# A change to a kernel

A Trainium2 kernel in Tile for eight cores. Each change is traced through the code before it is run; then its result is given, and at the end why.

## The inputs

From the reference program:

~~~python
kernel_name = 'mk_conv_attn_hybrid_d2_conv_nchw512_r2_9337fd'
~~~

The reference program's inputs, by name, type and shape, before any split over the cores:

~~~text
x: bfloat16 [4, 256, 32, 32]
L0_conv_gn_weight: bfloat16 [256]
L0_conv_gn_bias: bfloat16 [256]
L0_conv_qkv_w: bfloat16 [768, 256]
L0_conv_qkv_b: bfloat16 [768]
L0_conv_out_w: bfloat16 [256, 256]
L0_conv_out_b: bfloat16 [256]
L1_attn_qW1: bfloat16 [256, 256]
L1_attn_qW2: bfloat16 [256, 256]
L1_attn_kW1: bfloat16 [256, 256]
L1_attn_kW2: bfloat16 [256, 256]
L1_attn_vW1: bfloat16 [256, 256]
L1_attn_vW2: bfloat16 [256, 256]
L1_attn_aWq: bfloat16 [256, 256]
L1_attn_aWk: bfloat16 [256, 256]
L1_attn_aWv: bfloat16 [256, 256]
L1_attn_Wout: bfloat16 [256, 256]
L1_ffn_gate_w: bfloat16 [256, 8]
L1_ffn_w1: bfloat16 [8, 256, 1024]
L1_ffn_b1: bfloat16 [8, 1024]
L1_ffn_w2: bfloat16 [8, 1024, 256]
L1_ffn_b2: bfloat16 [8, 256]
L1_ffn_ln_g: bfloat16 [256]
L1_ffn_ln_b: bfloat16 [256]
~~~

## The kernel

This version passes the check below.

~~~python
from contextlib import ExitStack
import numpy as np
import concourse.bass as bass
import concourse.tile as tile
from concourse import mybir
from concourse.replica_groups import get_cc_xor_peer_info, get_hbm_peer
BF = mybir.dt.bfloat16
FH = mybir.dt.float16
F32 = mybir.dt.float32
AF = mybir.ActivationFunctionType
OP = mybir.AluOpType
AX = mybir.AxisListType
PE_ENG = mybir.EngineType.PE
POOL = mybir.EngineType.Pool
ACT_ENG = mybir.EngineType.Activation
DVE_ENG = mybir.EngineType.DVE
SP_ENG = mybir.EngineType.SP
def input_shard_spec():
    return {"x": (("core_a", "core_b"), None, None, None)}
def kernel(tc, ins, outs):
    nc = tc.nc
    out = outs[0]
    half = nc.partition_id() % 2
    const = tc.sbuf_pool(name="const", bufs=1)
    with (
        const as cp,
        tc.sbuf_pool(name="work", bufs=2) as wk,
    ):
        ps_stack = ExitStack()
        psb = ps_stack.enter_context(tc.psum_pool(name="psb", bufs=2))
        pss = ps_stack.enter_context(tc.psum_pool(name="pss", bufs=4))
        ph_stack = ExitStack()
        cc_stack = ExitStack()
        ph = ph_stack.enter_context(tc.sbuf_pool(name="phase1", bufs=1))
        every = cp.tile([128, 2, 2, 8, 256], BF, name="every")
        q2_own = cp.tile([128, 2, 512], FH, name="q2_own")
        q2_peer = cp.tile([128, 2, 512], FH, name="q2_peer")
        op_own = cp.tile([128, 4, 256], FH, name="op_own")
        op_peer = cp.tile([128, 4, 256], FH, name="op_peer")
        ALL = {PE_ENG, ACT_ENG, DVE_ENG, POOL}
        ch = lambda a: slice(a * 128, (a + 1) * 128)
        x_sb = ph.tile([128, 2, 1024], BF, name="x_sb")
        xv = ins["x"][:, :, :, :].rearrange("b (c p) h w -> p (b c) (h w)", p=128)
        nc.sync.dma_start(out=x_sb[:, 0, :], in_=xv[:, 0, :])
        nc.scalar.dma_start(out=x_sb[:, 1, :], in_=xv[:, 1, :])
        gm = np.kron(np.eye(16, dtype=np.float16), np.full((8, 8), 0.125, np.float16))
        ca = np.concatenate([np.eye(128, dtype=np.float16), gm, np.tile(np.arange(8, dtype=np.float16), (128, 1))], 1)
        ca_d = nc.inline_tensor(ca, name="ca_d")
        consta = cp.tile([128, 264], FH, name="consta")
        nc.scalar.dma_start(out=consta[:], in_=ca_d[:, :])
        id_h = consta[:, 0:128]
        vec = cp.tile([128, 128], BF, name="vec")
        nc.vector.memset(vec[:], 0.0)
        vecb = cp.tile([128, 128], BF, name="vecb")
        nc.vector.memset(vecb[:], 0.0)
        dz = cp.tile([128, 512], BF, name="dz")
        nc.vector.memset(dz[:], 0.0)
        ldq = ExitStack()
        ldq.enter_context(tc.manual_schedule(engines={POOL, SP_ENG}))
        row = lambda k: ins[k][:].rearrange("(a p) -> a p", p=128)
        nc.gpsimd.dma_start(out=vec[0:2, :], in_=row("L0_conv_gn_weight"))
        nc.gpsimd.dma_start(out=vec[2:4, :], in_=row("L0_conv_gn_bias"))
        nc.gpsimd.dma_start(out=vec[4:10, :], in_=row("L0_conv_qkv_b"))
        qkvw = ph.tile([128, 6, 256], BF, name="qkvw")
        nc.sync.dma_start(out=qkvw[:], in_=ins["L0_conv_qkv_w"][:, :].rearrange("(a p) c -> p a c", p=128))
        nc.gpsimd.dma_start(out=vecb[10:12, :], in_=row("L1_ffn_ln_g"))
        nc.gpsimd.dma_start(out=vecb[12:14, :], in_=row("L1_ffn_ln_b"))
        ob_row = cp.tile([1, 256], BF, name="ob_row")
        nc.gpsimd.dma_start(out=ob_row[:], in_=ins["L0_conv_out_b"][:].rearrange("(o c) -> o c", o=1))
        wo = ph.tile([128, 2, 256], BF, name="wo")
        mat = lambda k: ins[k][:, :].rearrange("(a p) c -> p a c", p=128)
        nc.sync.dma_start(out=wo[:], in_=mat("L0_conv_out_w"))
        x_own = ph.tile([128, 2, 512], BF, name="x_own")
        for z in range(2):
            nc.sync.dma_start(out=x_own[:, :, z * 256:(z + 1) * 256], in_=xv[:, :, bass.ds(half * 256 + z * 512, 256)])
        W = {}
        for k in ["aWq", "aWk", "qW2", "aWv", "Wout", "vW2", "qW1", "kW1", "vW1", "kW2"]:
            W[k] = ph.tile([128, 2, 256], BF, name="w_" + k)
            nc.sync.dma_start(out=W[k][:], in_=mat("L1_attn_" + k))
        gate = cp.tile([128, 2, 8], BF, name="gate")
        nc.sync.dma_start(out=gate[:], in_=mat("L1_ffn_gate_w"))
        cb = np.concatenate([np.triu(np.ones((128, 128), np.float16)), np.tile(np.arange(1, 1025, dtype=np.float16), (128, 1))], 1)
        cb_d = nc.inline_tensor(cb, name="cb_d")
        constb = cp.tile([128, 1152], FH, name="constb")
        nc.sync.dma_start(out=vecb[16:32, :], in_=ins["L1_ffn_b2"][:, :].rearrange("e (a p) -> (e a) p", p=128))
        nc.sync.dma_start(out=vecb[32:96, :], in_=ins["L1_ffn_b1"][:, :].rearrange("e (a p) -> (e a) p", p=128))
        nc.sync.dma_start(out=constb[:], in_=cb_d[:, :])
        tri = constb[:, 0:128]
        iota = constb[:, 128:1152]
        w1 = cp.tile([128, 8, 2, 1024], BF, name="w1")
        w2 = cp.tile([128, 8, 8, 256], BF, name="w2")
        for e in range(8):
            nc.sync.dma_start(out=w1[:, e], in_=ins["L1_ffn_w1"][e].rearrange("(a p) f -> p a f", p=128))
            nc.sync.dma_start(out=w2[:, e], in_=ins["L1_ffn_w2"][e].rearrange("(a p) f -> p a f", p=128))
        ldq.close()
        one_b = cp.tile([1, 1], BF, name="one_b")
        nc.gpsimd.memset(one_b[:], 1.0)
        one_h = cp.tile([128, 128], FH, name="one_h")
        nc.gpsimd.memset(one_h[:], 1.0)
        nh4 = cp.tile([128, 2, 2], F32, name="nh4")
        nc.gpsimd.memset(nh4[:], -0.5)
        nhalf = cp.tile([128, 2], F32, name="nhalf")
        nc.gpsimd.memset(nhalf[:], -0.5)
        cc = cc_stack.enter_context(tc.collective(
            replica_groups=[list(range(8))],
            shared_outs=[q2_peer[:], op_peer[:], every[:]],
            sems=11,
        ))
        def to_peer(dst, src, sem):
            for arm in tc.SwitchCoreId([POOL]):
                pi = get_hbm_peer(arm.pa)
                cc.remote_dma(dst, src, remote_sem=cc.sems[sem], pid=pi.peer_pid, routing_id=pi.peer_routing_id, dma_engine_mask=pi.peer_dma_mask)
        def evict(eng, o, i):
            if eng == "v":
                nc.vector.tensor_copy(out=o, in_=i)
            else:
                nc.scalar.copy(out=o, in_=i)
        def warm(n, cols=512):
            p = pss.tile([128, 512], F32, name="warm", tag="s")
            for _ in range(n):
                nc.tensor.matmul(p[:, 0:cols], dz[:, 0:128], dz[:, 0:cols], start=True, stop=True)
        def transpose_mat(src, name, eng="v"):
            dst = ph.tile([128, 2, 256], BF, name=name)
            p = pss.tile([128, 2, 256], BF, name="tp", tag="s")
            for a in range(2):
                for b in range(2):
                    nc.tensor.transpose(p[:, b, ch(a)], src[:, a, ch(b)], id_b[:])
            evict(eng, dst[:], p[:])
            return dst
        def mm256(lhs, rhs, name, eng="a", dt=FH):
            dst = ph.tile([128, 2, 256], dt, name=name)
            p = pss.tile([128, 2, 256], F32, name="mp", tag="s")
            for a in range(2):
                for k in range(2):
                    nc.tensor.matmul(p[:, a, :], lhs(k, a), rhs(k), start=(k == 0), stop=(k == 1))
            evict(eng, dst[:], p[:])
            return dst
        man = ExitStack()
        man.enter_context(tc.manual_schedule(engines=ALL))
        warm(8)
        mv = cp.tile([128, 2, 2], F32, name="mv")
        bst = cp.tile([128, 2, 6], F32, name="bst")
        dz1 = cp.tile([128, 1], F32, name="dz1")
        nc.vector.memset(dz1[:], 0.0)
        junk = ph.tile([128, 1024], FH, name="junk")
        s2 = cp.tile([128, 2], F32, name="s2")
        nc.scalar.activation(dz1[:], dz1[:], AF.Exp)
        nc.scalar.activation(junk[:, 0:512], x_sb[:, 1, 0:512], AF.Identity, accum_out=s2[:, 0:1])
        nc.scalar.activation(junk[:, 0:512], x_sb[:, 1, 0:512], AF.Square, accum_out=s2[:, 1:2])
        mw = cp.tile([128, 2], F32, name="mw")
        bsw = cp.tile([128, 6], F32, name="bsw")
        id_b = cp.tile([128, 128], BF, name="id_b")
        grp = cp.tile([128, 128], F32, name="grp")
        e_iota = cp.tile([128, 8], F32, name="e_iota")
        for h in range(2):
            nc.vector.bn_stats(out=bst[:, h, :], in_=x_sb[:, 0, h * 512:(h + 1) * 512])
        nc.vector.bn_aggr(out=mv[:, 0, :], in_=bst[:].rearrange("p a b -> p (a b)"))
        nc.vector.bn_stats(out=bsw[:], in_=x_sb[:, 1, 512:1024])
        nc.vector.scalar_tensor_tensor(out=mv[:, 0, 1:2], in0=mv[:, 0, 0:1], scalar=mv[:, 0, 0:1], in1=mv[:, 0, 1:2], op0=OP.mult, op1=OP.add)
        nc.vector.bn_aggr(out=mw[:], in_=bsw[:])
        nc.vector.tensor_copy(out=grp[:], in_=consta[:, 128:256])
        nc.vector.scalar_tensor_tensor(out=mw[:, 1:2], in0=mw[:, 0:1], scalar=mw[:, 0:1], in1=mw[:, 1:2], op0=OP.mult, op1=OP.add)
        nc.vector.tensor_scalar(out=mv[:, 1, :], in0=s2[:], scalar1=1.0 / 1024, scalar2=None, op0=OP.mult)
        nc.vector.scalar_tensor_tensor(out=mv[:, 1, :], in0=mw[:], scalar=0.5, in1=mv[:, 1, :], op0=OP.mult, op1=OP.add)
        nc.gpsimd.tensor_copy(out=id_b[:], in_=id_h[:])
        nc.gpsimd.tensor_copy(out=e_iota[:], in_=consta[:, 256:264])
        M = mm256(lambda k, a: qkvw[:, k, ch(a)], lambda k: qkvw[:, 2 + k, :], "M", "a")
        vp = pss.tile([128, 128], BF, name="vp", tag="s")
        nc.tensor.transpose(vp[:], vec[:], id_b[:])
        vT = cp.tile([128, 16], F32, name="vT")
        vTb = cp.tile([128, 16], BF, name="vTb")
        gp = pss.tile([128, 2, 2], F32, name="gp", tag="s")
        nc.tensor.matmul(gp[:].rearrange("p a b -> p (a b)"), grp[:], mv[:].rearrange("p a b -> p (a b)"), start=True, stop=True)
        warm(3)
        gs = cp.tile([128, 2, 2], F32, name="gs")
        gv = cp.tile([128, 2], F32, name="gv")
        nc.vector.tensor_copy(out=gs[:], in_=gp[:])
        nc.vector.tensor_tensor(out=gv[:], in0=gs[:, :, 0], in1=gs[:, :, 0], op=OP.mult)
        nc.vector.scalar_tensor_tensor(out=gv[:], in0=gs[:, :, 1], scalar=1e-5, in1=gv[:], op0=OP.add, op1=OP.subtract)
        nc.gpsimd.tensor_tensor(out=gv[:], in0=gv[:], in1=nhalf[:], op=OP.pow)
        nc.vector.tensor_copy(out=vT[:], in_=vp[:, 0:16])
        nc.vector.tensor_copy(out=vTb[:], in_=vp[:, 0:16])
        wkb_p = pss.tile([128, 2], F32, name="wkb_p", tag="s")
        for a in range(2):
            for k in range(2):
                nc.tensor.matmul(wkb_p[:, a:a + 1], qkvw[:, 2 + k, ch(a)], vTb[:, 4 + k:5 + k], start=(k == 0), stop=(k == 1))
        wkb = cp.tile([128, 2], F32, name="wkb")
        nc.scalar.mul(wkb[:], wkb_p[:], 0.0625)
        gsc = cp.tile([128, 2], F32, name="gsc")
        gbi = cp.tile([128, 2], F32, name="gbi")
        nc.vector.tensor_tensor(out=gsc[:], in0=gv[:], in1=vT[:, 0:2], op=OP.mult)
        nc.vector.tensor_tensor(out=gbi[:], in0=gs[:, :, 0], in1=gsc[:], op=OP.mult)
        nc.vector.tensor_tensor(out=gbi[:], in0=vT[:, 2:4], in1=gbi[:], op=OP.subtract)
        xn = ph.tile([128, 2, 1024], FH, name="xn")
        xo = ph.tile([128, 2, 512], FH, name="xo")
        for c in range(2):
            nc.vector.tensor_scalar(out=xo[:, c, :], in0=x_own[:, c, :], scalar1=gsc[:, c:c + 1], scalar2=gbi[:, c:c + 1], op0=OP.mult, op1=OP.add)
        for c in range(2):
            nc.vector.tensor_scalar(out=xn[:, c, :], in0=x_sb[:, c, :], scalar1=gsc[:, c:c + 1], scalar2=gbi[:, c:c + 1], op0=OP.mult, op1=OP.add)
        woT = transpose_mat(wo, "woT", "a")
        warm(2)
        WVO = mm256(lambda k, a: qkvw[:, 4 + k, ch(a)], lambda k: woT[:, k, :], "WVO", "a")
        qm = ph.tile([128, 2, 512], FH, name="qm")
        for a in range(2):
            p = pss.tile([128, 512], F32, name="qp", tag="s")
            for k in range(2):
                nc.tensor.matmul(p[:], M[:, k, ch(a)], xo[:, k, :], start=(k == 0), stop=(k == 1))
            nc.scalar.activation(qm[:, a, :], p[:], AF.Identity, bias=wkb[:, a:a + 1], scale=0.0625)
        aqT = transpose_mat(W["aWq"], "aqT", "a")
        V = ph.tile([128, 8, 256], FH, name="V")
        def Vmm(j, eng):
            p = pss.tile([128, 2, 256], F32, name="vpp", tag="s")
            for i in range(2):
                for k in range(2):
                    nc.tensor.matmul(p[:, i, :], xn[:, k, ch(2 * j + i)], WVO[:, k, :], start=(k == 0), stop=(k == 1))
            evict(eng, V[:, 2 * j:2 * j + 2, :], p[:])
        xT = ph.tile([128, 4, 256], F32, name="xT")
        xTh = ph.tile([128, 4, 256], FH, name="xTh")
        ob = ph.tile([128, 256], F32, name="ob")
        obr = ph.tile([1, 256], FH, name="obr")
        def ob_row_mm():
            p = pss.tile([1, 256], F32, name="ob_p", tag="s")
            for k in range(2):
                nc.tensor.matmul(p[:], vTb[:, 8 + k:9 + k], woT[:, k, :], start=(k == 0), stop=False)
            nc.tensor.matmul(p[:], one_b[:], ob_row[:], start=False, stop=True)
            nc.scalar.copy(out=obr[:], in_=p[:])
        def ob_mm():
            p = pss.tile([128, 256], F32, name="obb", tag="s")
            nc.tensor.matmul(p[:], one_h[0:1, :], obr[:], start=True, stop=True)
            nc.scalar.copy(out=ob[:], in_=p[:])
        def xT_mm():
            p = pss.tile([128, 4, 256], FH, name="xtp", tag="s")
            for i in range(4):
                for c in range(2):
                    nc.tensor.transpose(p[:, i, ch(c)], xo[:, c, ch(i)], id_h[:])
            nc.scalar.copy(out=xTh[:], in_=p[:])
            for i in range(4):
                nc.gpsimd.tensor_tensor(out=xT[:, i, :], in0=xTh[:, i, :], in1=ob[:], op=OP.add)
        t = ph.tile([128, 4, 256], F32, name="t")
        Ps, Zs, PTs, ms = {}, {}, {}, {}
        def S(i):
            sp = psb.tile([128, 1024], F32, name="sp", tag="b")
            for h in range(2):
                for k in range(2):
                    nc.tensor.matmul(sp[:, h * 512:(h + 1) * 512], qm[:, k, ch(i)], xn[:, k, h * 512:(h + 1) * 512], start=(k == 0), stop=(k == 1))
            nm = wk.tile([128, 1], F32, name="nm")
            nc.vector.tensor_reduce(out=nm[:], in_=sp[:], axis=AX.X, op=OP.max, negate=True)
            Ps[i] = (sp, nm)
        def E(i):
            sp, nm = Ps[i]
            P = ph.tile([128, 1024], FH, name="P", bufs=3)
            Z = wk.tile([128, 1], F32, name="Z", bufs=4)
            nc.scalar.activation(P[:], sp[:], AF.Exp, bias=nm[:], accum_out=Z[:])
            Ps[i], Zs[i] = P, Z
        def T(i):
            p = pss.tile([128, 8, 128], FH, name="ptp", tag="s")
            PT = ph.tile([128, 8, 128], FH, name="PT", bufs=2)
            for j in range(8):
                nc.tensor.transpose(p[:, j, :], Ps[i][:, ch(j)], id_h[:])
            nc.vector.tensor_copy(out=PT[:, 0:4], in_=p[:, 0:4])
            nc.scalar.copy(out=PT[:, 4:8], in_=p[:, 4:8])
            PTs[i] = PT
        def O(i):
            op = pss.tile([128, 256], F32, name="op", tag="s")
            for j in range(8):
                nc.tensor.matmul(op[:], PTs[i][:, j, :], V[:, j, :], start=(j == 0), stop=(j == 7))
            rz = wk.tile([128, 1], F32, name="rz")
            nc.vector.reciprocal(out=rz[:], in_=Zs[i][:])
            nc.vector.scalar_tensor_tensor(out=t[:, i, :], in0=op[:], scalar=rz[:], in1=xT[:, i, :], op0=OP.mult, op1=OP.add)
            s6 = wk.tile([128, 6], F32, name="s6a")
            m2 = wk.tile([128, 2], F32, name="m2a", bufs=4)
            nc.vector.bn_stats(out=s6[:], in_=t[:, i, :])
            nc.vector.bn_aggr(out=m2[:], in_=s6[:])
            r = wk.tile([128, 1], F32, name="ra", bufs=4)
            nc.vector.tensor_scalar(out=r[:], in0=m2[:, 1:2], scalar1=1e-5, scalar2=None, op0=OP.add)
            nc.gpsimd.tensor_tensor(out=r[:], in0=r[:], in1=nhalf[:, 0:1], op=OP.pow)
            ms[i] = (m2, r)
        xl = ph.tile([128, 2, 512], FH, name="xl")
        xts = {}
        def L(i):
            m2, r = ms[i]
            xt = wk.tile([128, 256], FH, name="xt")
            nc.vector.tensor_scalar(out=xt[:], in0=t[:, i, :], scalar1=m2[:, 0:1], scalar2=r[:], op0=OP.subtract, op1=OP.mult)
            xts[i] = xt
        def X(i):
            xp = pss.tile([128, 2, 128], FH, name="xp", tag="s")
            for c in range(2):
                nc.tensor.transpose(xp[:, c, :], xts[i][:, ch(c)], id_h[:])
            nc.scalar.copy(out=xl[:, :, ch(i)], in_=xp[:])
        W1h = {}
        for k in ("qW1", "kW1", "vW1"):
            W1h[k] = ph.tile([128, 2, 256], BF, name="h_" + k)
            nc.gpsimd.tensor_scalar(out=W1h[k][:], in0=W[k][:], scalar1=0.5, scalar2=None, op0=OP.mult)
        S(0)
        ob_row_mm()
        akT = transpose_mat(W["aWk"], "akT", "a")
        E(0)
        Vmm(0, "v")
        S(1)
        ob_mm()
        E(1)
        xT_mm()
        Vmm(1, "v")
        Vmm(2, "v")
        T(0)
        S(2)
        Vmm(3, "a")
        E(2)
        R = mm256(lambda k, a: aqT[:, k, ch(a)], lambda k: akT[:, k, :], "R")
        O(0)
        T(1)
        S(3)
        E(3)
        q2T = transpose_mat(W["qW2"], "q2T", "a")
        avT = transpose_mat(W["aWv"], "avT", "a")
        L(0)
        O(1)
        X(0)
        T(2)
        QR = mm256(lambda k, a: q2T[:, k, ch(a)], lambda k: R[:, k, :], "QR")
        AO = mm256(lambda k, a: avT[:, k, ch(a)], lambda k: W["Wout"][:, k, :], "AO")
        L(1)
        O(2)
        X(1)
        T(3)
        v2T = transpose_mat(W["vW2"], "v2T", "a")
        vbp = pss.tile([128, 128], BF, name="vbp", tag="s")
        nc.tensor.transpose(vbp[:], vecb[:], id_b[:])
        vTB = cp.tile([128, 128], F32, name="vTB")
        nc.scalar.copy(out=vTB[:], in_=vbp[:])
        gatef = cp.tile([128, 2, 8], FH, name="gatef")
        for c in range(2):
            nc.gpsimd.tensor_scalar(out=gatef[:, c, :], in0=gate[:, c, :], scalar1=vTB[:, 10 + c:11 + c], scalar2=None, op0=OP.mult)
        bb = cp.tile([128, 2, 128], BF, name="bb")
        for c in range(2):
            nc.gpsimd.tensor_copy(out=bb[:, c, :], in_=vTB[:, 12 + c:13 + c].to_broadcast([128, 128]))
        L(2)
        O(3)
        X(2)
        hs = {k: ph.tile([128, 2, 512], FH, name="hh_" + k) for k in ("qW1", "kW1", "vW1")}
        def silu_mm(k, h):
            sl = slice(h * 256, (h + 1) * 256)
            p = pss.tile([128, 2, 256], F32, name="hp", tag="s")
            for a in range(2):
                for c in range(2):
                    nc.tensor.matmul(p[:, a, :], W1h[k][:, c, ch(a)], xl[:, c, sl], start=(c == 0), stop=(c == 1))
            th = ph.tile([128, 2, 256], F32, name="th", bufs=2)
            nc.scalar.activation(th[:], p[:], AF.Tanh)
            nc.vector.scalar_tensor_tensor(out=hs[k][:, :, sl], in0=th[:], scalar=1.0, in1=p[:], op0=OP.add, op1=OP.mult)
        def q_mm(h):
            sl = slice(h * 256, (h + 1) * 256)
            p = pss.tile([128, 2, 256], F32, name="qqp", tag="s")
            for a in range(2):
                n = 0
                for src, wt in ((xl, R), (hs["qW1"], QR)):
                    for k in range(2):
                        nc.tensor.matmul(p[:, a, :], wt[:, k, ch(a)], src[:, k, sl], start=(n == 0), stop=(n == 3))
                        n += 1
            nc.scalar.copy(out=q2_own[:, :, sl], in_=p[:])
        k_own = ph.tile([128, 2, 512], FH, name="k_own")
        v_own = ph.tile([128, 4, 256], FH, name="v_own")
        def k_mm(h):
            sl = slice(h * 256, (h + 1) * 256)
            p = pss.tile([128, 2, 256], F32, name="kp", tag="s")
            for a in range(2):
                for k in range(2):
                    nc.tensor.matmul(p[:, a, :], W["kW2"][:, k, ch(a)], hs["kW1"][:, k, sl], start=(k == 0), stop=(k == 1))
            nc.vector.tensor_tensor(out=k_own[:, :, sl], in0=p[:], in1=xl[:, :, sl], op=OP.add)
        def v_mm():
            p = ps2.tile([128, 4, 256], F32, name="vv", tag="b")
            for i in range(4):
                n = 0
                for src, wt in ((xl, AO), (hs["vW1"], VAO)):
                    for k in range(2):
                        nc.tensor.matmul(p[:, i, :], src[:, k, ch(i)], wt[:, k, :], start=(n == 0), stop=(n == 3))
                        n += 1
            nc.vector.tensor_copy(out=v_own[:, 0:2, :], in_=p[:, 0:2, :])
            nc.scalar.copy(out=v_own[:, 2:4, :], in_=p[:, 2:4, :])
        silu_mm("qW1", 0)
        L(3)
        silu_mm("kW1", 0)
        VAO = mm256(lambda k, a: v2T[:, k, ch(a)], lambda k: AO[:, k, :], "VAO")
        X(3)
        q_mm(0)
        silu_mm("qW1", 1)
        k_mm(0)
        silu_mm("kW1", 1)
        q_mm(1)
        to_peer(q2_peer[:], q2_own[:], 0)
        silu_mm("vW1", 0)
        k_mm(1)
        silu_mm("vW1", 1)
        gc_p = pss.tile([128, 8], F32, name="gc_p", tag="s")
        for k in range(2):
            nc.tensor.matmul(gc_p[:], bb[:, k, :], gate[:, k, :], start=(k == 0), stop=(k == 1))
        gc = cp.tile([128, 8], F32, name="gc")
        nc.scalar.copy(out=gc[:], in_=gc_p[:])
        gn_p = pss.tile([128, 8], F32, name="gn_p", tag="s")
        for k in range(2):
            nc.tensor.matmul(gn_p[:], one_h[:], gatef[:, k, :], start=(k == 0), stop=(k == 1))
        gn_sum = cp.tile([128, 8], F32, name="gn_sum")
        nc.scalar.mul(gn_sum[:], gn_p[:], -1.0 / 256)
        gatec = cp.tile([128, 2, 8], FH, name="gatec")
        nc.gpsimd.tensor_tensor(out=gatec[:], in0=gatef[:], in1=gn_sum[:].rearrange("p (o e) -> p o e", o=1).to_broadcast([128, 2, 8]), op=OP.add)
        ps_stack.close()
        ps2 = ps_stack.enter_context(tc.psum_pool(name="ps2", bufs=4, reuse_waits="tile"))
        P1 = ph.tile([128, 4, 1024], FH, name="P1")
        vs = ph.tile([128, 4, 256], FH, name="vs")
        sps = {}
        def s1_own(j):
            sps[j] = ps2.tile([128, 1024], F32, name="sp1", tag="b")
            for k in range(2):
                nc.tensor.matmul(sps[j][:, 0:512], k_own[:, k, ch(j)], q2_own[:, k, :], start=(k == 0), stop=(k == 1))
        def s1_peer(j):
            p = sps[j]
            for k in range(2):
                nc.tensor.matmul(p[:, 512:1024], k_own[:, k, ch(j)], q2_peer[:, k, :], start=(k == 0), stop=(k == 1))
            nm = wk.tile([128, 1], F32, name="nm1")
            nc.vector.tensor_reduce(out=nm[:], in_=p[:], axis=AX.X, op=OP.max, negate=True)
            Z = wk.tile([128, 1], F32, name="Z1", bufs=4)
            nc.scalar.activation(P1[:, j, :], p[:], AF.Exp, bias=nm[:], accum_out=Z[:])
            return Z
        def vscale(j, Z):
            nc.vector.reciprocal(out=Z[:], in_=Z[:])
            nc.vector.tensor_scalar(out=vs[:, j, :], in0=v_own[:, j, :], scalar1=Z[:], scalar2=None, op0=OP.mult)
        og = {}
        def oj(w, j):
            if j == 0 and w == 0:
                for i in range(2):
                    og[0, i] = ps2.tile([128, 2, 256], F32, name="og0", tag="b")
                    if i == 0:
                        for _ in range(3):
                            nc.tensor.matmul(og[0, 0][:], dz[:, 0:128], dz[:], start=True, stop=True)
            if j == 0 and w == 1:
                og[1] = ps2.tile([128, 4, 256], F32, name="og1", tag="b")
            for i in range(4):
                q = 512 * (1 - w) + i * 128
                o = og[1][:, i, :] if w else og[0, i // 2][:, i % 2, :]
                nc.tensor.matmul(o, P1[:, j, q:q + 128], vs[:, j, :], start=(j == 0 and i % 2 == 0), stop=(w == 0 and j == 3), skip_group_check=True)
        s1_own(0)
        cc.wait_inc(cc.sems[0], 16, acquire=[q2_peer[:]])
        z0 = s1_peer(0)
        s1_own(1)
        z1 = s1_peer(1)
        s1_own(2)
        z2 = s1_peer(2)
        v_mm()
        vscale(0, z0)
        s1_own(3)
        z3 = s1_peer(3)
        oj(0, 0)
        vscale(1, z1)
        oj(1, 0)
        oj(0, 1)
        vscale(2, z2)
        oj(0, 2)
        vscale(3, z3)
        oj(0, 3)
        for i in range(2):
            h = slice(2 * i, 2 * i + 2)
            evict("v", op_own[:, 2 * i, :], og[0, i][:, 0, :])
            evict("a", op_own[:, 2 * i + 1, :], og[0, i][:, 1, :])
            to_peer(op_peer[:, h, :], op_own[:, h, :], 1 + i)
        for j in range(1, 4):
            oj(1, j)
        un = cp.tile([128, 4, 256], FH, name="un")
        th2 = cp.tile([128, 4, 256], FH, name="th2")
        nb = cp.tile([128, 4], F32, name="nb")
        t2 = cp.tile([128, 4, 256], F32, name="t2")
        s6b = cp.tile([128, 4, 6], F32, name="s6b")
        m2b = cp.tile([128, 4, 2], F32, name="m2b")
        rb = cp.tile([128, 4, 2], F32, name="rb")
        res = cp.tile([128, 4, 256], FH, name="res")
        l = cp.tile([128, 4, 8], F32, name="l")
        m8 = cp.tile([128, 4, 8], F32, name="m8")
        mi = cp.tile([128, 4, 8], mybir.dt.uint32, name="mi")
        eq = cp.tile([128, 4, 2, 8], FH, name="eq")
        sel = cp.tile([128, 4, 8], FH, name="sel")
        lp = {}
        def ID(pr):
            for i in (2 * pr, 2 * pr + 1):
                nc.tensor.matmul(og[1][:, i, :], id_h[:], op_peer[:, i, :], start=False, stop=True, skip_group_check=True)
        def A(pr):
            cs = (2 * pr, 2 * pr + 1)
            for q, i in enumerate(cs):
                nc.vector.tensor_tensor(out=t2[:, i, :], in0=og[1][:, i, :], in1=t[:, i, :], op=OP.add)
            ps = slice(2 * pr, 2 * pr + 2)
            for i in cs:
                nc.scalar.copy(out=th2[:, i, :], in_=t2[:, i, :])
            for i in cs:
                nc.vector.bn_stats(out=s6b[:, i, :], in_=t2[:, i, :])
            for i in cs:
                nc.vector.bn_aggr(out=m2b[:, i, :], in_=s6b[:, i, :])
            nc.vector.tensor_scalar(out=rb[:, ps, 0], in0=m2b[:, ps, 1], scalar1=1.0 + 1e-5, scalar2=1e-10, op0=OP.mult, op1=OP.add)
            nc.gpsimd.tensor_tensor(out=rb[:, ps, 0], in0=rb[:, ps, 0], in1=nhalf[:], op=OP.pow)
        xu = cp.tile([128, 4, 2, 128], FH, name="xu")
        def U(pr):
            xp = ps2.tile([128, 2, 2, 128], FH, name="xp2", tag="b")
            for q in range(2):
                for c in range(2):
                    nc.tensor.transpose(xp[:, q, c, :], th2[:, 2 * pr + q, ch(c)], id_h[:])
            nc.scalar.copy(out=xu[:, 2 * pr:2 * pr + 2], in_=xp[:])
        def G(pr):
            lp[pr] = ps2.tile([128, 2, 8], F32, name="lp", tag="b")
            for q in range(2):
                for k in range(2):
                    nc.tensor.matmul(lp[pr][:, q, :], xu[:, 2 * pr + q, k, :], gatec[:, k, :], start=(k == 0), stop=(k == 1))
        def N(pr):
            ps = slice(2 * pr, 2 * pr + 2)
            nc.vector.scalar_tensor_tensor(out=nb[:, ps], in0=m2b[:, ps, 0], scalar=-1.0, in1=rb[:, ps, 0], op0=OP.mult, op1=OP.mult)
            for i in (2 * pr, 2 * pr + 1):
                nc.scalar.activation(un[:, i, :], t2[:, i, :], AF.Identity, scale=rb[:, i, 0:1], bias=nb[:, i:i + 1])
        ex = cp.tile([128, 4, 8], F32, name="ex")
        ew = cp.tile([128, 2, 4], F32, name="ew")
        b48 = lambda ap: ap.to_broadcast([128, 4, 8])
        def gate_w1():
            nc.vector.tensor_tensor(out=ex[:], in0=l[:], in1=b48(m8[:, :, 0:1]), op=OP.subtract)
            nc.vector.tensor_tensor(out=ew[:, 1, :], in0=m8[:, :, 1], in1=m8[:, :, 0], op=OP.subtract)
            nc.scalar.activation(ex[:], ex[:], AF.Exp)
            nc.scalar.activation(ew[:, 1, :], ew[:, 1, :], AF.Exp)
            nc.scalar.activation(dz1[:], dz1[:], AF.Gelu)
        def RT(pr):
            cs = (2 * pr, 2 * pr + 1)
            ps = slice(2 * pr, 2 * pr + 2)
            nc.vector.tensor_tensor(out=l[:, ps, :], in0=lp[pr][:], in1=rb[:, ps, 0:1].to_broadcast([128, 2, 8]), op=OP.mult)
            nc.vector.tensor_tensor(out=l[:, ps, :], in0=l[:, ps, :], in1=gc[:].rearrange("p (o e) -> p o e", o=1).to_broadcast([128, 2, 8]), op=OP.add)
            for i in cs:
                nc.vector.max(out=m8[:, i, :], in_=l[:, i, :])
            for i in cs:
                nc.vector.max_index(out=mi[:, i, :], in_max=m8[:, i, :], in_values=l[:, i, :])
            for k in range(2):
                nc.vector.tensor_tensor(out=eq[:, ps, k, :], in0=e_iota[:].rearrange("p (o e) -> p o e", o=1).to_broadcast([128, 2, 8]), in1=mi[:, ps, k:k + 1].to_broadcast([128, 2, 8]), op=OP.is_equal)
            nc.vector.tensor_tensor(out=sel[:, ps, :], in0=eq[:, ps, 0, :], in1=eq[:, ps, 1, :], op=OP.add)
        cc.wait_inc(cc.sems[1], 16, acquire=[op_peer[:, 0:2, :]])
        ID(0)
        A(0)
        cc.wait_inc(cc.sems[2], 16, acquire=[op_peer[:, 2:4, :]])
        ID(1)
        U(0)
        G(0)
        A(1)
        U(1)
        G(1)
        N(0)
        RT(0)
        N(1)
        RT(1)
        wm = ps2.tile([128, 512], F32, name="wm", tag="b")
        for _ in range(4):
            nc.tensor.matmul(wm[:], dz[:, 0:128], dz[:], start=True, stop=True)
        ps_stack.close()
        psf = ps_stack.enter_context(tc.psum_pool(name="psf", bufs=2, reuse_waits="tile"))
        ph_stack.close()
        ffn = ph_stack.enter_context(tc.sbuf_pool(name="ffn", bufs=1, reuse_waits="tile"))
        rkp = psf.tile([128, 5, 8], F32, name="rkp", tag="x")
        ybuf = ffn.tile([128, 2, 1536], BF, name="ybuf")
        ytmps = []
        for b in range(2):
            yt = ffn.tile([128, 2, 512], BF, name="ytmp%d" % b)
            nc.gpsimd.memset(yt[:], 0.0)
            ytmps.append(yt)
        for i in (4, 0, 1, 2, 3):
            for j in range(min(i + 1, 4)):
                nc.tensor.matmul(rkp[:, i, :], tri[:] if j == i else one_h[:], sel[:, j, :], start=(j == 0), stop=(j == min(i, 3)))
        cnt_i = cp.tile([1, 8], mybir.dt.int32, name="cnt_i")
        nc.vector.tensor_scalar(out=cnt_i[:], in0=rkp[0:1, 4, :], scalar1=1.0, scalar2=None, op0=OP.max)
        gate_w1()
        rk = cp.tile([128, 4, 8], F32, name="rk")
        nc.vector.tensor_tensor(out=rk[:], in0=rkp[:, 0:4, :], in1=sel[:], op=OP.mult)
        reg = {}
        _, counts = nc.values_load_multi_w_load_instructions(
            cnt_i[:], engines=(DVE_ENG, PE_ENG, ACT_ENG), min_val=1, max_val=512,
            skip_runtime_bounds_check_because="an expert's count is clamped to 1 and its tokens are at most 512",
        )
        for k, en in (("dve", nc.vector), ("pe", nc.tensor), ("act", nc.scalar)):
            for g in range(2):
                rs = [en.shape_register(4 * g + q) for q in range(4)]
                en.move_shape(rs, [[(1, counts[4 * g + q]), (1, 1), (1, 1), (1, 1)] for q in range(4)])
                for q in range(4):
                    reg[k, 4 * g + q] = rs[q]
        Zg = cp.tile([128, 4], F32, name="Zg")
        wh = cp.tile([128, 2, 4], F32, name="wh")
        def gate_w2():
            nc.vector.memset(ew[:, 0, :], 1.0)
            nc.vector.tensor_reduce(out=Zg[:], in_=ex[:], axis=AX.X, op=OP.add)
            nc.vector.reciprocal(out=Zg[:], in_=Zg[:])
            nc.vector.tensor_tensor(out=wh[:], in0=ew[:], in1=Zg[:].rearrange("p (o i) -> p o i", o=1).to_broadcast([128, 2, 4]), op=OP.mult)
        st = cp.tile([128, 8], F32, name="st")
        st2 = cp.tile([128, 8], F32, name="st2")
        st_i = cp.tile([1, 8], mybir.dt.int32, name="st_i")
        gsl = cp.tile([128, 4, 8], F32, name="gsl")
        AB = cp.tile([128, 2, 4], F32, name="AB")
        gtm = cp.tile([128, 2, 4, 8], F32, name="gtm")
        svs = []
        def starts():
            nc.vector.memset(st[:, 0:1], 0.0)
            nc.vector.tensor_copy(out=st[:, 1:8], in_=rkp[:, 4, 0:7])
            for d, x0, x1 in ((1, st, st2), (2, st2, st), (4, st, st2)):
                nc.vector.tensor_copy(out=x1[:, 0:d], in_=x0[:, 0:d])
                nc.vector.tensor_tensor(out=x1[:, d:8], in0=x0[:, d:8], in1=x0[:, 0:8 - d], op=OP.add)
            nc.vector.tensor_copy(out=st_i[:], in_=st2[0:1, :])
            _, sv = nc.values_load_multi_w_load_instructions(
                st_i[:], engines=(POOL, DVE_ENG), min_val=0, max_val=1024,
                skip_runtime_bounds_check_because="the experts' slots are 1024 in all",
            )
            svs.extend(sv)
            nc.vector.tensor_tensor(out=gsl[:], in0=rkp[:, 0:4, :], in1=b48(st2[:].rearrange("p (o e) -> p o e", o=1)), op=OP.add)
            for k in range(2):
                nc.vector.tensor_tensor(out=gtm[:, k], in0=gsl[:], in1=eq[:, :, k, :], op=OP.mult)
            nc.vector.tensor_reduce(out=AB[:].rearrange("p k i -> p (k i)"), in_=gtm[:].rearrange("p k i e -> p (k i) e"), axis=AX.X, op=OP.add)
        Pes, xss, hs2, xps = {}, {}, {}, {}
        def onehot(e):
            dve = reg["dve", e]
            Pe = ffn.tile([128, 4, 512], BF, name="Pe", bufs=3)
            for i in range(4):
                nc.vector.tensor_scalar(out=Pe[:, i, :].shape_from_register(dve), in0=iota[:, 0:512].shape_from_register(dve), scalar1=rk[:, i, e:e + 1], scalar2=None, op0=OP.is_equal)
            Pes[e] = Pe
        def dispatch(e, tag="x"):
            pe = reg["pe", e]
            for c in range(2):
                xsp = psf.tile([128, 512], F32, name="xsp", tag=tag)
                for i in range(4):
                    nc.tensor.matmul(xsp[:].shape_from_register(pe), un[:, i, ch(c)], Pes[e][:, i, :].shape_from_register(pe), start=(i == 0), stop=(i == 3))
                xps[e, c] = xsp
        def xs_evict(e, engs="va"):
            xs = ffn.tile([128, 2, 512], BF, name="xs", bufs=3)
            for c in range(2):
                r = reg[{"v": "dve", "a": "act"}[engs[c]], e]
                o, i = xs[:, c, :].shape_from_register(r), xps[e, c][:].shape_from_register(r)
                if engs[c] == "v":
                    nc.vector.tensor_scalar(out=o, in0=i, scalar1=vTB[:, 10 + c:11 + c], scalar2=vTB[:, 12 + c:13 + c], op0=OP.mult, op1=OP.add)
                else:
                    nc.scalar.activation(o, i, AF.Identity, scale=vTB[:, 10 + c:11 + c], bias=vTB[:, 12 + c:13 + c])
            xss[e] = xs
        def up(e, f):
            pe, act = reg["pe", e], reg["act", e]
            if f == 0:
                hs2[e] = ffn.tile([128, 8, 512], BF, name="h", bufs=2)
            p = psf.tile([128, 512], F32, name="hpp", tag="h", bufs=3)
            for k in range(2):
                nc.tensor.matmul(p[:].shape_from_register(pe), w1[:, e, k, ch(f)], xss[e][:, k, :].shape_from_register(pe), start=(k == 0), stop=(k == 1))
            nc.scalar.activation(hs2[e][:, f, :].shape_from_register(act), p[:].shape_from_register(act), AF.Gelu, bias=vTB[:, 32 + e * 8 + f:33 + e * 8 + f])
        yps = {}
        def down(e, c, f):
            pe = reg["pe", e]
            if f == 0:
                yps[e, c] = psf.tile([128, 512], F32, name="yp", tag="y")
            nc.tensor.matmul(yps[e, c][:].shape_from_register(pe), w2[:, e, f, ch(c)], hs2[e][:, f, :].shape_from_register(pe), start=(f == 0), stop=(f == 7))
        def y_out(e, c):
            dve, last = reg["dve", e], e == 7
            if last and c:
                act = reg["act", e]
                nc.scalar.activation(ytmps[1][:, 1, :].shape_from_register(act), yps[7, 1][:].shape_from_register(act), AF.Identity, bias=vTB[:, 31:32])
                return
            nc.vector.tensor_scalar(out=ytmps[e % 2][:, c, :].shape_from_register(dve), in0=yps[e, c][:].shape_from_register(dve), scalar1=vTB[:, 16 + 2 * e + c:17 + 2 * e + c], scalar2=None, op0=OP.add)
            if last:
                nc.vector.tensor_copy(out=ybuf[:, c, bass.ds(svs[e], 512)], in_=ytmps[e % 2][:, c, :])
            elif c:
                nc.gpsimd.tensor_copy(out=ybuf[:, :, bass.ds(svs[e], 512)], in_=ytmps[e % 2][:])
        PAB = ffn.tile([128, 2, 2, 1024], FH, name="PAB")
        PS = ffn.tile([128, 4, 1024], FH, name="PS")
        PT = ffn.tile([128, 8, 512], FH, name="PTs")
        def slot_mats(i):
            for k in range(2):
                nc.vector.tensor_scalar(out=PAB[:, k, i % 2, :], in0=iota[:], scalar1=AB[:, k, i:i + 1], scalar2=wh[:, k, i:i + 1], op0=OP.is_equal, op1=OP.mult)
            nc.vector.tensor_tensor(out=PS[:, i, :], in0=PAB[:, 0, i % 2, :], in1=PAB[:, 1, i % 2, :], op=OP.add)
        def slot_T(b):
            p = psf.tile([128, 512], FH, name="ptp2", tag="fin", bufs=1)
            for i in range(4):
                nc.tensor.transpose(p[:, ch(i)], PS[:, i, ch(b)], id_h[:])
            evict("va"[b % 2], PT[:, b, :], p[:])
        def residual(i):
            if i == 0:
                nc.vector.tensor_scalar(out=rb[:, :, 1], in0=m2b[:, :, 1], scalar1=1e-5, scalar2=None, op0=OP.add)
                nc.gpsimd.tensor_tensor(out=rb[:, :, 1], in0=rb[:, :, 1], in1=nh4[:].rearrange("p a b -> p (a b)"), op=OP.pow)
            rr = wk.tile([128, 2], F32, name="rr")
            nc.gpsimd.tensor_tensor(out=rr[:, 0:1], in0=m2b[:, i, 0:1], in1=rb[:, i, 1:2], op=OP.mult)
            nc.gpsimd.tensor_scalar(out=rr[:, 1:2], in0=rb[:, i, 1:2], scalar1=1.0, scalar2=None, op0=OP.add)
            nc.gpsimd.tensor_scalar(out=res[:, i, :], in0=t2[:, i, :], scalar1=rr[:, 1:2], scalar2=rr[:, 0:1], op0=OP.mult, op1=OP.subtract)
        onehot(0)
        dispatch(0)
        onehot(1)
        dispatch(1, "y")
        xs_evict(0, "av")
        xs_evict(1, "vv")
        onehot(2)
        for f in range(3):
            up(0, f)
        dispatch(2)
        xs_evict(2, "vv")
        for f in range(3, 8):
            up(0, f)
        starts()
        onehot(3)
        gate_w2()
        for e in range(7):
            for f in range(8):
                up(e + 1, f)
                if e and e + 2 < 8:
                    if f == 1:
                        dispatch(e + 2)
                    if f == 3:
                        xs_evict(e + 2)
                        if e + 3 < 8:
                            onehot(e + 3)
                if f >= 2:
                    for c in range(2):
                        down(e, c, f - 2)
                if f in (2, 5) and e >= 4:
                    slot_T(3 * (e - 4) + (f == 5))
            for f in range(6, 8):
                for c in range(2):
                    down(e, c, f)
            for c in range(2):
                y_out(e, c)
            if e < 4:
                slot_mats(e)
                residual(e)
            if e in (4, 5):
                slot_T(3 * (e - 4) + 2)
        for c in range(2):
            for f in range(8):
                down(7, c, f)
            y_out(7, c)
        ysl = ffn.tile([128, 2, 8, 128], BF, name="ysl")
        def y_T(c, engs):
            for b in range(2):
                p = psf.tile([128, 4, 128], BF, name="ytp", tag="h", bufs=3)
                for q in range(4):
                    nc.tensor.transpose(p[:, q, :], ybuf[:, c, ch(4 * b + q)], id_b[:])
                evict(engs[b], ysl[:, c, 4 * b:4 * b + 4, :], p[:])
        fin = {}
        def fin_res(c, h):
            fin[c, h] = psf.tile([128, 256], F32, name="fin", tag=("fin", "x", "x", "y")[2 * c + h], bufs=(1, 2, 2, 2)[2 * c + h])
            for i in range(2):
                nc.tensor.matmul(fin[c, h][:, ch(i)], res[:, 2 * h + i, ch(c)], id_h[:], start=(i == 0), stop=False, skip_group_check=True)
        def fin_mm(c, h):
            for b in range(8):
                nc.tensor.matmul(fin[c, h][:], ysl[:, c, b, :], PT[:, b, h * 256:(h + 1) * 256], start=False, stop=(b == 7), skip_group_check=True)
        ov = out[:, :, :, :].rearrange("b (c p) h w -> p b c (h w)", p=128)
        def near(arm, q):
            return get_cc_xor_peer_info(arm.logical - arm.logical % 8 + q, q, node_id_4=arm.node_id_4).peer_dma_mask.bit_count() == 16
        def emit(c, h):
            evict("va"[h], every[:, c, h, 0, :], fin[c, h][:])
            for arm in tc.SwitchCoreId([POOL]):
                r = arm.logical % 8
                if r:
                    pi = get_cc_xor_peer_info(arm.logical, r, node_id_4=arm.node_id_4)
                    sem = cc.sems[3 + 4 * near(arm, r) + 2 * c + h]
                    cc.remote_dma(every[:, c, h, r, :], every[:, c, h, 0, :], remote_sem=sem, pid=pi.peer_pid, routing_id=pi.peer_routing_id, dma_engine_mask=pi.peer_dma_mask)
                else:
                    for k in (1, 0):
                        qs = [q for q in range(1, 8) if near(arm, q) == bool(k)]
                        n = sum(get_cc_xor_peer_info(arm.logical + q, q, node_id_4=arm.node_id_4).peer_dma_mask.bit_count() for q in qs)
                        cc.wait_inc(cc.sems[3 + 4 * k + 2 * c + h], n, acquire=[every[:, c, h, q, :] for q in qs])
        y_T(0, "vv")
        nc.vector.tensor_copy(out=ybuf[:, 1, bass.ds(svs[7], 512)], in_=ytmps[1][:, 1, :])
        fin_res(0, 0)
        fin_res(0, 1)
        fin_res(1, 0)
        fin_mm(0, 0)
        y_T(1, "va")
        emit(0, 0)
        fin_mm(0, 1)
        emit(0, 1)
        fin_mm(1, 0)
        emit(1, 0)
        fin_res(1, 1)
        fin_mm(1, 1)
        emit(1, 1)
        man.close()
        for arm in tc.SwitchCoreId([SP_ENG]):
            if arm.logical % 8 == 0:
                for c in range(2):
                    for h in range(2):
                        for k in (True, False):
                            bs = [b for b in range(4) if near(arm, 2 * b + 1) == k]
                            n = bs[-1] - bs[0] + 1
                            qs = [q for q in range(1, 8) if near(arm, q) == k]
                            assert n == len(bs) and sorted(qs + [0] * k) == list(range(2 * bs[0], 2 * bs[0] + 2 * n))
                            o3 = ov[:, bs[0]:bs[0] + n, c, h * 512:(h + 1) * 512]
                            i3 = every[:, c, h, 2 * bs[0]:2 * bs[0] + 2 * n, :].rearrange("p (b g) f -> p b (g f)", g=2)
                            nc.sync.dma_start(out=o3, in_=i3)
        cc_stack.close()
        ph_stack.close()
        ps_stack.close()
~~~

## The check

Each version is built for the chip and then run in the instruction-level simulator with its race detector on. The run must end, and the outputs must be finite and agree with the reference within bounds. A version can fail by a data race, a semaphore race, a deadlock, NaN or inf, wrong values, a read of memory that it has not written, or a refusal by the build. The simulator fills memory that was never written with NaN and refuses most reads of bytes that still belong to an earlier tile. Tile gives a tile its slot at its first write; tiles of one tag take their slots in the order in which the code first writes them, while other ready work may be reordered; a deadlock over slots is found when the kernel is built.

## Change 1, to the kernel above

~~~diff
--- before.py
+++ after.py
@@ -552,7 +552,7 @@
         psf = ps_stack.enter_context(tc.psum_pool(name="psf", bufs=2, reuse_waits="tile"))
         ph_stack.close()
         ffn = ph_stack.enter_context(tc.sbuf_pool(name="ffn", bufs=1, reuse_waits="tile"))
-        rkp = psf.tile([128, 5, 8], F32, name="rkp", tag="x")
+        rkp = psf.tile([128, 5, 8], F32, name="rkp", tag="fin", bufs=1)
         ybuf = ffn.tile([128, 2, 1536], BF, name="ybuf")
         ytmps = []
         for b in range(2):
@@ -600,7 +600,7 @@
                 nc.vector.tensor_tensor(out=x1[:, d:8], in0=x0[:, d:8], in1=x0[:, 0:8 - d], op=OP.add)
             nc.vector.tensor_copy(out=st_i[:], in_=st2[0:1, :])
             _, sv = nc.values_load_multi_w_load_instructions(
-                st_i[:], engines=(POOL, DVE_ENG), min_val=0, max_val=1024,
+                st_i[:], engines=(POOL, DVE_ENG, ACT_ENG), min_val=0, max_val=1024,
                 skip_runtime_bounds_check_because="the experts' slots are 1024 in all",
             )
             svs.extend(sv)
@@ -647,15 +647,14 @@
                 yps[e, c] = psf.tile([128, 512], F32, name="yp", tag="y")
             nc.tensor.matmul(yps[e, c][:].shape_from_register(pe), w2[:, e, f, ch(c)], hs2[e][:, f, :].shape_from_register(pe), start=(f == 0), stop=(f == 7))
         def y_out(e, c):
-            dve, last = reg["dve", e], e == 7
-            if last and c:
-                act = reg["act", e]
-                nc.scalar.activation(ytmps[1][:, 1, :].shape_from_register(act), yps[7, 1][:].shape_from_register(act), AF.Identity, bias=vTB[:, 31:32])
+            b2 = vTB[:, 16 + 2 * e + c:17 + 2 * e + c]
+            if e == 7:
+                nc.vector.tensor_scalar(out=ybuf[:, c, bass.ds(svs[e], 256)], in0=yps[e, c][:, 0:256], scalar1=b2, scalar2=None, op0=OP.add)
+                nc.scalar.activation(ybuf[:, c, bass.ds(svs[e] + 256, 256)], yps[e, c][:, 256:512], AF.Identity, bias=b2)
                 return
-            nc.vector.tensor_scalar(out=ytmps[e % 2][:, c, :].shape_from_register(dve), in0=yps[e, c][:].shape_from_register(dve), scalar1=vTB[:, 16 + 2 * e + c:17 + 2 * e + c], scalar2=None, op0=OP.add)
-            if last:
-                nc.vector.tensor_copy(out=ybuf[:, c, bass.ds(svs[e], 512)], in_=ytmps[e % 2][:, c, :])
-            elif c:
+            dve = reg["dve", e]
+            nc.vector.tensor_scalar(out=ytmps[e % 2][:, c, :].shape_from_register(dve), in0=yps[e, c][:].shape_from_register(dve), scalar1=b2, scalar2=None, op0=OP.add)
+            if c:
                 nc.gpsimd.tensor_copy(out=ybuf[:, :, bass.ds(svs[e], 512)], in_=ytmps[e % 2][:])
         PAB = ffn.tile([128, 2, 2, 1024], FH, name="PAB")
         PS = ffn.tile([128, 4, 1024], FH, name="PS")
@@ -668,7 +667,7 @@
             p = psf.tile([128, 512], FH, name="ptp2", tag="fin", bufs=1)
             for i in range(4):
                 nc.tensor.transpose(p[:, ch(i)], PS[:, i, ch(b)], id_h[:])
-            evict("va"[b % 2], PT[:, b, :], p[:])
+            evict("v", PT[:, b, :], p[:])
         def residual(i):
             if i == 0:
                 nc.vector.tensor_scalar(out=rb[:, :, 1], in0=m2b[:, :, 1], scalar1=1e-5, scalar2=None, op0=OP.add)
@@ -690,9 +689,10 @@
         xs_evict(2, "vv")
         for f in range(3, 8):
             up(0, f)
+        onehot(3)
         starts()
-        onehot(3)
         gate_w2()
+        sl = [(5, 2), (5, 4), (5, 6), (6, 1), (6, 3), (6, 5), (6, 7)]
         for e in range(7):
             for f in range(8):
                 up(e + 1, f)
@@ -700,28 +700,24 @@
                     if f == 1:
                         dispatch(e + 2)
                     if f == 3:
-                        xs_evict(e + 2)
+                        xs_evict(e + 2, "va" if e < 4 else "vv")
                         if e + 3 < 8:
                             onehot(e + 3)
                 if f >= 2:
                     for c in range(2):
                         down(e, c, f - 2)
-                if f in (2, 5) and e >= 4:
-                    slot_T(3 * (e - 4) + (f == 5))
+                if (e, f) in sl:
+                    slot_T(sl.index((e, f)))
             for f in range(6, 8):
                 for c in range(2):
                     down(e, c, f)
             for c in range(2):
                 y_out(e, c)
+            if 1 <= e < 5:
+                slot_mats(e - 1)
             if e < 4:
-                slot_mats(e)
                 residual(e)
-            if e in (4, 5):
-                slot_T(3 * (e - 4) + 2)
-        for c in range(2):
-            for f in range(8):
-                down(7, c, f)
-            y_out(7, c)
+        slot_T(7)
         ysl = ffn.tile([128, 2, 8, 128], BF, name="ysl")
         def y_T(c, engs):
             for b in range(2):
@@ -753,14 +749,21 @@
                         qs = [q for q in range(1, 8) if near(arm, q) == bool(k)]
                         n = sum(get_cc_xor_peer_info(arm.logical + q, q, node_id_4=arm.node_id_4).peer_dma_mask.bit_count() for q in qs)
                         cc.wait_inc(cc.sems[3 + 4 * k + 2 * c + h], n, acquire=[every[:, c, h, q, :] for q in qs])
-        y_T(0, "vv")
-        nc.vector.tensor_copy(out=ybuf[:, 1, bass.ds(svs[7], 512)], in_=ytmps[1][:, 1, :])
+        for f in range(8):
+            down(7, 0, f)
+        y_out(7, 0)
+        for f in range(4):
+            down(7, 1, f)
+        y_T(0, "va")
+        for f in range(4, 8):
+            down(7, 1, f)
+        y_out(7, 1)
         fin_res(0, 0)
         fin_res(0, 1)
         fin_res(1, 0)
         fin_mm(0, 0)
+        emit(0, 0)
         y_T(1, "va")
-        emit(0, 0)
         fin_mm(0, 1)
         emit(0, 1)
         fin_mm(1, 0)
~~~

### Trace

1. Hunks in order.
 - `rkp` moves from tag "x" (2 bufs) to tag "fin" with `bufs=1`.
 - `starts()` loads the slot starts into ACT registers as well.
 - `y_out` for e = 7 no longer uses `ytmps`. DVE writes `ybuf` at `svs[7]` from `yps[7,c][:, 0:256]`, and ACT writes at `svs[7]+256` from `[:, 256:512]`.
 - `slot_T` evicts on DVE only.
 - `onehot(3)` goes before `starts()`.
 - The list `sl` places seven `slot_T` calls, and `slot_T(7)` follows the loop.
 - `xs_evict` is "vv" from e = 4.
 - `slot_mats` runs one expert later.
 - The downs of expert 7 move after the definitions and interleave with `y_T(0)`. The late `tensor_copy` from `ytmps[1]` is gone, and `emit(0, 0)` goes before `y_T(1)`.

2. `rkp` on "fin". The tags of `psf` are x 2, h 3, y 2, fin 1, which is 8 banks, unchanged. `rkp` is 160 bytes per partition and fits one bank. Its readers are `cnt_i`, `rk`, the `st` copy and `gsl`, the last two inside `starts()`. The next "fin" tile is `ptp2`, first written by `slot_T(0)` at (5,2). Does any reader of `rkp` come after that write? No: `starts()` precedes `for e in range(7)`, so the slot is released long before. Closed, with no cycle.

3. ACT registers. `svs[e] + 256` is used by `nc.scalar.activation`, and `engines=(POOL, DVE_ENG, ACT_ENG)` supplies the value on that engine. Bounds: max 1024 + 256 + 256 = 1536, the width of `ybuf`. The DVE half reaches at most 1280. Closed.

4. Moving `onehot(3)`. "Pe" has 3 bufs, and `onehot(3)` takes the slot of `Pes[0]`, whose reader `dispatch(0)` was issued earlier on PE and waits for nothing later. The call reads `rk` and `reg["dve", 3]`, both written earlier. Closed.

5. `sl` and `slot_mats`. The trips are e = 1 → `slot_mats(0)`, e = 2 → 1, e = 4 → 3. `PS` is complete at the end of e = 4. `slot_T(0)` is at (5,2), `slot_T(2)` at (5,6), `slot_T(3)` at (6,1), `slot_T(6)` at (6,7), and 7 comes after the loop. All of b = 0..7 appear once, each after `PS`. `PT[:, b, :]` is thus written before `fin_mm`. With one "fin" buffer, each transpose waits for the prior DVE evict. Could DVE be stuck behind something needing that PE transpose? Between them on DVE are `xs_evict`, `onehot` and `y_out`, which need only PE work issued earlier than the next `slot_T`. No cycle is seen.

6. The removed copy from `ytmps[1]`. It wrote `ybuf[:, 1]` for expert 7, and `y_out(7, 1)` now does so directly. For e = 6 the Pool copy writes both c with 512 columns from `svs[6]`, overlapping expert 7's columns. `y_out(6, 1)` precedes `y_out(7, 0)` in the code, so Tile records the write-after-write on `ybuf` and sets the wait. Closed by tracked accesses.

7. DVE and ACT on one bank. `yps[7, c]` is one 2 KiB bank, read by DVE in its lower half and by ACT in its upper half. The Trainium skill's PSUM page says that two engines on one bank and quadrant collide even when both only read disjoint columns. Is anything ordering them? Both are accesses to one Tile tile, and Tile serializes any same-bank pair of two engines within a tensor. The bank conflict closes.

8. What do these two instructions read? The writer is `nc.tensor.matmul(yps[e, c][:].shape_from_register(pe), ...)` with `pe = reg["pe", 7]`, set by `move_shape(rs, [[(1, counts[...]), ...`. It writes columns 0 up to count 7 only. The readers `yps[e, c][:, 0:256]` and `yps[e, c][:, 256:512]` carry no register: all 512 columns are read. 512 tokens with two choices make 1024 slots over eight experts, a mean of 128. Taking count 7 = 128 as a working number, DVE reads columns 128..255 and ACT reads 256..511 that no matmul of this tile wrote. Only a count of 512 would cover the read, and that needs every token to choose expert 7.

9. Does anything else write those columns in this tile? The first touch is `down(7, c, 0)` with `start=(f == 0)`. The Trainium skill says on its PSUM page that such a first matmul clears bits over the bank, not data, so the bytes past the count stay as they were. No memset of `yps` exists. The "y" slots formerly held `xsp` from `dispatch(1, "y")` and the `yp` tiles of experts 0 to 6, each written up to its own count, and before those the tiles of `ps2`. Columns 128..511 therefore hold another tile's bytes or bytes never written.

10. Did the old code avoid this read? Its PSUM reads were all `yps[...].shape_from_register(...)`, landing in `ytmps`, which `nc.gpsimd.memset(yt[:], 0.0)` filled in full; the 512-wide copy then read only written SBUF. The new lines drop that step for expert 7, while experts 0 to 6 keep it.

11. Would the stale columns spoil values? The starts sum the unclamped counts, so `svs[7]` + count 7 = 1024 (or more if the clamp acts). Column j ≥ count 7 lands at or beyond `ybuf` column 1024, and `y_T` reads only `ch(0)` to `ch(7)`, 0..1023. The garbage never reaches an output. The fault is thus in the read itself, which the check refuses: bytes still belonging to an earlier tile, or never written.

12. The tail. `y_T(0)` uses tag "h", whose `hpp` slots are freed by Gelu on ACT, and it reads `ybuf[:, 0]` after `y_out(7, 0)`. The downs (7,1,4..7) follow on PE and need only `hs2[7]`. `fin_res(1, 1)` on "y" takes a slot released by `y_out(7, 0)`. `emit(0, 0)` before `y_T(1)` needs `fin[0,0]`, complete after `fin_mm(0, 0)`. Wait counts and semaphores of `emit` are untouched. No deadlock and no semaphore fault is found.

13. Weighing. Tags, order, registers and bounds hold. The one fault is the fixed-width read of `yps[7, c]`, met on every schedule whenever expert 7 has fewer than 512 tokens, at the first `y_out(7, 0)`. It should be refused as a read of another tile's or unwritten PSUM. The remaining doubt is whether the simulator follows ownership of these PSUM columns that finely; if not, the values would agree.

Verdict before the run: it reads memory that it has not written, or goes out of bounds (chance of passing: 13 in 100).

### Result

The version read memory that it had not written, or went out of bounds.

~~~text
concourse.bass_interp.WorkerFailure: Worker process crashed during simulation: 1 (exit code 1), 2 (exit code 1), 3 (exit code 1), 4 (exit code 1), 5 (exit code 1), 6 (exit code 1), 7 (exit code 1), 8 (exit code 1)
Worker 1 raised RuntimeError: Attempt to read data for psum tensor yp_3227 (id: 173) accessed memory that's potentially conflicting with
- og1_1316 (line 435, id: 64)
(The other workers' errors are in this exception's `raised`, and on stderr.)
~~~

## Trying a fix

Steps 8 and 9 found this fault: `yp_3227` (id 173) is a `yps` tile read at fixed width, and columns past its register count still belong to `og1_1316` (line 435, id 64). A repair must write all 512 columns before both reads; `down` can do so at `f == 0`.

~~~diff
--- before.py
+++ after.py
@@ -646,4 +646,6 @@
             if f == 0:
                 yps[e, c] = psf.tile([128, 512], F32, name="yp", tag="y")
+                if e == 7:
+                    nc.tensor.matmul(yps[e, c][:], dz[:, 0:128], dz[:], start=True, stop=True)
             nc.tensor.matmul(yps[e, c][:].shape_from_register(pe), w2[:, e, f, ch(c)], hs2[e][:, f, :].shape_from_register(pe), start=(f == 0), stop=(f == 7))
         def y_out(e, c):
~~~

The zero product writes the whole bank. The first real matmul has `start=True`, which clears bits and not data, so columns past the count stay zero and belong to `yp`. Both halves then read written bytes, and the excess lands at `ybuf` column 1024 or later. No tile or bank is added. The remaining risk is a second fault in the reordered tail, where `ybuf` is now written by DVE and ACT at register offsets. Chance of passing: 85 in 100.

The patched version passed the check.

The run confirms the cause and the cure for this check; it was not made on a chip. The cause's "A repair must write all 512 columns before both reads" is too strong: one read limited by `reg["dve", 7]`, with its output limited too, would mend `y_out`, at the price of the change's split between DVE and ACT. The patch keeps that split and costs one full-width matmul per `c` on PE. It makes the bytes read defined; the surplus columns reach no output with it or without it.

## Why change 1 failed

The check decides the case: it refuses most reads of bytes that still belong to an earlier tile, this one included, whether or not the value reaches an output. Before the change, the count-limited reads of `yps` and the `memset` of `ytmps` kept these lines within it.

A chip would likely only fetch stale words: they land from `svs[7]` plus the count on, that is at column 1024 or later, and `y_T` reads columns 0 to 1023. Not run on a chip.

The trace in hindsight. The forecast was right, by the right cause. Steps 8 and 9 decided it.

Step 5 is false in a detail: "Between them on DVE are `xs_evict`, `onehot` and `y_out`". `onehot(e + 3)` needs e + 3 < 8, so its last call is at e = 4, before the first `slot_T` at (5,2).

The result settles step 13's doubt: ownership is followed down to those columns. Steps 5 and 12 closed the deadlock question; that conclusion stands with the patched version, which keeps those lines.

To carry over. When a change replaces a count-limited read, in PSUM or in SBUF, by a fixed-width one, check that every column it reads has been written in that same tile first, even if the surplus columns never reach an output.
